# A change to a kernel

A Trainium2 kernel in Tile. Each change is traced through the code before it is run; then its result is given, and at the end why.

## The kernel

This version passes the check below. Parts that the changes do not touch are left out, as marked.

~~~python
import math
from contextlib import ExitStack
import concourse.bass as bass
import concourse.tile as tile
from concourse import mybir
from concourse.masks import make_identity, make_upper_triangular
from concourse._compat import with_exitstack
F32 = mybir.dt.float32
I32 = mybir.dt.int32
U8 = mybir.dt.uint8
AF = mybir.ActivationFunctionType
ALU = mybir.AluOpType
AX = mybir.AxisListType
PSUM = bass.MemoryType.PSUM
DRAM = bass.MemoryType.DRAM
P = 128
EPS = 1e-5
NEG = 1e30
TOP_K = 8
EARLY = 6
ER = 2
CUT = 11
FIXED = (
# ... lines 24 to 28 left out
SPARE = 1024
def most_extra(tokens: int, experts: int) -> int:
    pairs, least = tokens * TOP_K, min(t * q for t, q in FIXED)
    return max(
        min(m * -(-(tokens - least) // P), (pairs - m * least + m * (P - 1)) // P)
        for m in range(1, experts + 1)
    )
@with_exitstack
def kernel_body(
    ctx: ExitStack,
    tc: tile.TileContext,
    x: bass.AP,
# ... lines 41 to 62 left out
):
    nc = tc.nc
    B, S, D = x.shape
    M = cn.shape[1]
    FF = w_up_t.shape[1]
    E, MI, _ = w_dn.shape
    NT = B * S
    NTT = NT // P
    TPB = S // P
    DC = D // P
    MC = M // P
    FC = FF // P
    NX = most_extra(NT, E)
    LS = NT + 272
    IL = -(-(E * LS + P) // SPARE) * SPARE
    XW = D + E
    xf = x.rearrange("b s d -> (b s) d")
    of = out.rearrange("b s d -> (b s) d")
    const = ctx.enter_context(tc.tile_pool(name="const", bufs=1))
    small = ctx.enter_context(tc.tile_pool(name="small", bufs=8))
    layers = ctx.enter_context(ExitStack())
    lay = layers.enter_context(tc.tile_pool(name="lay", bufs=1))
    dram = ctx.enter_context(tc.tile_pool(name="dram", bufs=1, space=DRAM))
    xn_d = dram.tile([NT + SPARE, XW], F32, name="xn_d")
    xa_d = dram.tile([CUT * P + P, XW], F32, name="xa_d")
    acc_d = dram.tile([NT + SPARE, D], F32, name="acc_d")
    il_d = dram.tile([IL, 1], I32, name="il_d")
    xe_d = dram.tile([1, NX], I32, name="xe_d")
    xi_d = dram.tile([P, NX], I32, name="xi_d")
    hot_d = dram.tile([NX, E], F32, name="hot_d")
    ident = const.tile([P, P], F32, name="ident")
    make_identity(nc, ident)
    ones = const.tile([P, P], F32, name="ones")
    nc.vector.memset(ones, 1.0)
    eps_t = const.tile([P, 1], F32, name="eps_t")
    nc.vector.memset(eps_t, EPS)
    x_sb = lay.tile([P, NTT, D], F32, name="x_sb")
    def load_x(b):
        nc.sync.dma_start(
            out=x_sb[:, b * TPB : (b + 1) * TPB, :],
            in_=xf[b * S : (b + 1) * S, :].rearrange("(c p) d -> p c d", p=P),
        )
    def ln_stats(src):
        st = small.tile([P, 6], F32, tag="st", name="st")
        nc.vector.bn_stats(st, src)
        mv = small.tile([P, 2], F32, tag="mv", name="mv")
        nc.vector.bn_aggr(mv, st)
        sd = small.tile([P, 1], F32, tag="sd", name="sd")
        nc.scalar.activation(sd, mv[:, 1:2], AF.Sqrt, bias=eps_t)
        rstd = small.tile([P, 1], F32, tag="rstd", name="rstd")
        nc.vector.reciprocal(rstd, sd)
        nmr = small.tile([P, 1], F32, tag="nmr", name="nmr")
        nc.vector.scalar_tensor_tensor(
            out=nmr, in0=mv[:, 0:1], scalar=-1.0, in1=rstd, op0=ALU.mult, op1=ALU.mult
        )
        return mv[:, 0:1], rstd, nmr
    def normalize(dst, src):
        _, rstd, nmr = ln_stats(src)
        nc.scalar.activation(dst, src, AF.Identity, bias=nmr, scale=rstd)
    def transpose_to(ps_pool, src, dst):
        n = src.shape[1] // P
        ps = ps_pool.tile([P, 512], F32, tag="tr", name="tr")
        for c in range(n):
            nc.tensor.transpose(
                ps[:, c * P : (c + 1) * P], src[:, c * P : (c + 1) * P], ident
            )
        nc.scalar.copy(dst, ps[:, : n * P].rearrange("p (c t) -> p c t", t=P))
    with tc.tile_pool(name="ffw", bufs=1) as ffw, tc.tile_pool(
        name="fwork", bufs=2
    ) as fwork, tc.tile_pool(name="fh", bufs=3) as fh, tc.tile_pool(
        name="xt", bufs=2
    ) as xt_p, tc.tile_pool(name="ps_dn", bufs=1, space=PSUM) as ps_dn, tc.tile_pool(
        name="ps_gu", bufs=3, space=PSUM
    ) as ps_gu, tc.tile_pool(name="ps_t0", bufs=1, space=PSUM) as ps_t0:
        HS, HB = S // 2, TPB // 2
        room = x_sb[:, TPB : 2 * TPB, :]
        hid = x_sb[:, 2 * TPB : 4 * TPB, :].rearrange("p t d -> p (t d)").rearrange(
            "p (f s) -> p f s", s=HS
        )
        ys = [x_sb[:, 3 * TPB + i, :] for i in range(TPB)]
        kp = ffw.tile([1, 1], F32, name="kp")
        nc.scalar.dma_start(out=kp, in_=decay)
        load_x(0)
        def load_cn(dst, b, c0, n):
            nc.sync.dma_start(
                out=dst,
                in_=cn[b, c0 * P : (c0 + n) * P, :].rearrange("(c p) d -> p c d", p=P),
            )
        def load_square(dst, w):
            nc.sync.dma_start(out=dst, in_=w.rearrange("(c p) e -> p c e", p=P))
        cns = [xt_p.tile([P, MC // 2, D], F32, tag="xh", name="xh") for _ in range(2)]
        for h in range(2):
            load_cn(cns[h], 0, h * (MC // 2), MC // 2)
        win0 = xt_p.tile([P, DC, D], F32, tag="xt", name="xt", bufs=1)
        load_square(win0, w_in_t)
        load_square(room, w_out_t)
        wup = ffw.tile([P, DC, FF], F32, name="wup")
        wgt = ffw.tile([P, DC, FF], F32, name="wgt")
        wdn = ffw.tile([P, FC, D], F32, name="wdn")
        for h in range(2):
            cs = bass.ts(h, FC // 2)
            nc.sync.dma_start(
                out=wdn[:, cs, :],
                in_=w_down_t.rearrange("(c p) o -> p c o", p=P)[:, cs, :],
            )
        for q in range(4):
            cols = bass.ts(q, FF // 4)
            for wt, src in ((wgt, w_gate_t), (wup, w_up_t)):
                nc.sync.dma_start(
                    out=wt[:, :, cols], in_=src[:, cols].rearrange("(c p) f -> p c f", p=P)
                )
        beta_t = ffw.tile([P, D], F32, name="beta_t")
        nc.scalar.dma_start(out=beta_t, in_=beta.partition_broadcast(P))
        had = ffw.tile([P, P], F32, name="had")
        nc.scalar.dma_start(out=had, in_=hadamard)
        b_in_c = ffw.tile([P, DC], F32, name="b_in_c")
        nc.scalar.dma_start(out=b_in_c, in_=b_in.rearrange("(c p) -> p c", p=P))
        b_out_t = ffw.tile([P, D], F32, name="b_out_t")
        nc.scalar.dma_start(out=b_out_t, in_=b_out.partition_broadcast(P))
        gamma_t = ffw.tile([P, D], F32, name="gamma_t")
        nc.scalar.dma_start(out=gamma_t, in_=gamma.partition_broadcast(P))
        su_t = ffw.tile([P, D], F32, name="su_t")
        nc.scalar.dma_start(out=su_t, in_=su_ug.partition_broadcast(P))
        sud_t = ffw.tile([P, FC], F32, name="sud_t")
        nc.scalar.dma_start(out=sud_t, in_=su_dp)
        wsu_t = ffw.tile([P, 2 * FC], F32, name="wsu_t")
        nc.scalar.dma_start(out=wsu_t, in_=ws_ug)
        wsd_t = ffw.tile([P, D], F32, name="wsd_t")
        nc.scalar.dma_start(out=wsd_t, in_=ws_dp.partition_broadcast(P))
        def rstd_of(sd):
            rstd = small.tile([P, 1], F32, tag="rstd", name="rstd")
            nc.vector.reciprocal(rstd, sd)
            return rstd
        def stats(src):
            st = small.tile([P, 6], F32, tag="st", name="st")
            nc.vector.bn_stats(st, src)
            mv = small.tile([P, 2], F32, tag="mv", name="mv")
            nc.vector.bn_aggr(mv, st)
            sd = small.tile([P, 1], F32, tag="sd", name="sd")
            nc.scalar.activation(sd, mv[:, 1:2], AF.Sqrt, bias=eps_t)
            return mv, sd
        def scaled(dst, src, mv, sd):
            rstd = rstd_of(sd)
            nmr = small.tile([P, 1], F32, tag="nmr", name="nmr")
            nc.vector.scalar_tensor_tensor(
                out=nmr, in0=mv[:, 0:1], scalar=-1.0, in1=rstd, op0=ALU.mult, op1=ALU.mult
            )
            nc.scalar.activation(dst, src, AF.Identity, bias=nmr, scale=rstd)
        xts, xhs, summ = {}, {}, {}
        def normal_rows(b, ts, ys):
            got = {i: stats(x_sb[:, b * TPB + i, :]) for i in ts}
            for i in ts:
                xt = x_sb[:, b * TPB + i, :]
                scaled(ys[i], xt, *got[i])
                nc.gpsimd.tensor_add(xt, xt, beta_t)
        def rows_of(b, ts, ys):
            xs = {i: x_sb[:, b * TPB + i, :] for i in ts}
            got = {}
            for i in ts:
                nc.vector.tensor_add(ys[i], ys[i], summ[b])
                got[i] = stats(ys[i])
                yield
            for i in ts:
                mv, sd = got[i]
                nc.vector.scalar_tensor_tensor(
                    out=ys[i], in0=ys[i], scalar=mv[:, 0:1], in1=gamma_t,
                    op0=ALU.subtract, op1=ALU.mult,
                )
                nc.vector.scalar_tensor_tensor(
                    out=xs[i], in0=ys[i], scalar=rstd_of(sd), in1=xs[i],
                    op0=ALU.mult, op1=ALU.add,
                )
                got[i] = stats(xs[i])
                yield
            zs = {}
            for i in ts:
                zs[i] = fwork.tile([P, D], F32, tag="z", name="z")
                scaled(zs[i], xs[i], *got[i])
                nc.gpsimd.tensor_mul(zs[i], zs[i], su_t)
            yield
            for i in ts:
                s = fwork.tile([P, D], F32, tag="s", name="s", bufs=1)
                r = fwork.tile([P, D], F32, tag="r", name="r", bufs=1)
                half_transform(zs[i], s, r)
                if b not in xts:
                    xts[b] = xt_p.tile([P, DC, S], F32, tag="xt", name="xt", bufs=1)
                transpose_to(ps_t0, r, xts[b][:, :, i * P : (i + 1) * P])
                yield
        def half_transform(z, s, r):
            zv = z.rearrange("p (h l c) -> p h l c", h=2, l=2)
            sv = s.rearrange("p (h l c) -> p h l c", h=2, l=2)
            nc.vector.tensor_add(sv[:, :, 0, :], zv[:, :, 0, :], zv[:, :, 1, :])
            nc.vector.tensor_sub(sv[:, :, 1, :], zv[:, :, 0, :], zv[:, :, 1, :])
            H = D // 2
            nc.vector.tensor_add(r[:, :H], s[:, :H], s[:, H:])
            nc.vector.tensor_sub(r[:, H:], s[:, :H], s[:, H:])
        def prep_had(b, cols):
            if b not in xhs:
                xhs[b] = xt_p.tile([P, DC, S], F32, tag="xh", name="xh")
            for c in range(DC):
                ps = ps_gu.tile([P, 512], F32, tag="gu", name="gu")
                n = cols.stop - cols.start
                nc.tensor.matmul(ps[:, :n], had, xts[b][:, c, cols], start=True, stop=True)
                nc.scalar.copy(xhs[b][:, c, cols], ps[:, :n])
        def gate_up(b, fc, cols, h):
            n = cols.stop - cols.start
            fs = bass.ts(fc, P)
            g = ps_gu.tile([P, 512], F32, tag="gu", name="gu")
            u = ps_gu.tile([P, 512], F32, tag="gu", name="gu")
            for ps, wt in ((g, wgt), (u, wup)):
                for c in range(DC):
                    nc.tensor.matmul(
                        ps[:, :n], wt[:, c, fs], xhs[b][:, c, cols],
                        start=(c == 0), stop=(c == DC - 1),
                    )
            sg = fh.tile([P, S], F32, tag="sg", name="sg", bufs=2)
            nc.scalar.activation(
                sg[:, :n], g[:, :n], AF.Silu, scale=wsu_t[:, FC + fc : FC + fc + 1]
            )
            nc.vector.scalar_tensor_tensor(
# ... lines 283 to 285 left out
        def accumulators():
            return [
                ps_dn.tile([P, 512], F32, tag=f"dn{i}", name=f"dn{i}") for i in range(TPB)
            ]
        def down(acc, h, fc):
            for i, ps in enumerate(acc):
                nc.tensor.matmul(
                    ps[:, :D], h[:, i * P : (i + 1) * P], wdn[:, fc, :],
                    start=(fc == 0), stop=(fc == FC - 1),
                )
        def finish_rows(b, acc):
            for i, ps in enumerate(acc):
                xt = x_sb[:, b * TPB + i, :]
                y = fwork.tile([P, D], F32, tag="y", name="y")
                nc.vector.tensor_mul(y, ps[:, :D], wsd_t)
                nc.gpsimd.tensor_add(xt, xt, y)
        def prep_summary(b):
            ps = ps_t0.tile([P, 512], F32, tag="tr", name="tr")
            nc.tensor.matmul(ps[:, :D], pick[:, b - 1, :], summary, start=True, stop=True)
            summ[b] = fwork.tile([P, D], F32, tag="summ", name="summ")
            nc.vector.tensor_copy(summ[b], ps[:, :D])
        with tc.manual_schedule(engines={mybir.EngineType.PE, mybir.EngineType.DVE, mybir.EngineType.Activation}):
# ... lines 308 to 311 left out
            while n < M:
# ... lines 313 to 317 left out
                k2 = small.tile([1, 1], F32, tag="k2", name="k2")
# ... lines 319 to 321 left out
            pick = ffw.tile([B - 1, B - 1, P], F32, name="pick")
# ... lines 323 to 326 left out
            wps = ps_t0.tile([P, 512], F32, tag="tr", name="tr")
            for c in range(MC):
                nc.tensor.matmul(
                    wps[:, c : c + 1], wrow[:, c * P : (c + 1) * P], ones[0:1, 0:1],
                    start=True, stop=True,
                )
            wcol = ffw.tile([P, MC], F32, name="wcol")
            nc.vector.tensor_copy(wcol, wps[:, :MC])
            wsum = small.tile([P, 1], F32, tag="wsum", name="wsum")
            nc.vector.reduce_sum(wsum, wcol, AX.X)
            wbps = ps_gu.tile([P, 512], F32, tag="gu", name="gu")
            nc.tensor.matmul(wbps[:, 0:1], ones, wsum, start=True, stop=True)
            wbar = ffw.tile([P, 1], F32, name="wbar")
# ... lines 340 to 342 left out
            nc.vector.tensor_scalar_mul(sud_t, sud_t, 1.0 / math.sqrt(FF))
            nc.vector.tensor_mul(wsu_t[:, :FC], wsu_t[:, :FC], sud_t)
            def states_of(csum, wt, nb):
                ps = ps_gu.tile([P, 512], F32, tag="gu", name="gu")
# ... lines 347 to 352 left out
                st = small.tile([P, DC, nb], F32, tag=f"st{nb}", name="stt", bufs=1)
# ... lines 354 to 357 left out
                )
                return st
            cps = ps_t0.tile([P, 512], F32, tag="tr", name="tr")
            for c in range(DC):
                for m in range(MC):
                    nc.tensor.matmul(
                        cps[:, c : c + 1],
                        cns[m // (MC // 2)][:, m % (MC // 2), c * P : (c + 1) * P],
                        wcol[:, m : m + 1], start=(m == 0), stop=(m == MC - 1),
                    )
            csum = small.tile([P, DC, 1], F32, tag="csum", name="csum", bufs=1)
            nc.vector.tensor_copy(csum, cps[:, :DC].unsqueeze(2))
            st0 = states_of(csum, win0, 1)
            stb = fwork.tile([P, DC, P], F32, tag="z", name="z")
            nc.vector.tensor_copy(stb, st0.to_broadcast([P, DC, P]))
            sps = ps_t0.tile([P, 512], F32, tag="tr", name="tr")
            for c in range(DC):
                nc.tensor.matmul(
                    sps[:, :D], stb[:, c, :], room[:, c, :], start=(c == 0), stop=(c == DC - 1)
                )
            summ[0] = fwork.tile([P, D], F32, tag="summ", name="summ")
            nc.vector.tensor_add(summ[0], sps[:, :D], b_out_t)
            def fold(cs):
                for c in cs:
                    ps = ps_gu.tile([P, 512], F32, tag="gu", name="gu")
                    nc.tensor.matmul(ps[:, :D], had, wdn[:, c, :], start=True, stop=True)
                    nc.scalar.copy(wdn[:, c, :], ps[:, :D])
            first = rows_of(0, range(HB), ys)
            for cs in (range(4), range(4, 8), range(8, 12), range(12, 14), range(14, FC)):
                next(first)
                fold(cs)
            for _ in first:
                pass
            prep_had(0, slice(0, HS))
            def across(q, engine, t):
                W = D // 4
                a, t = wdn[:, :, bass.ts(q, W)], t.rearrange("p (c w) -> p c w", w=W)
                bit = 1
                while bit < FC:
                    av = a.rearrange("p (h l r) o -> p h l r o", l=2, r=bit)
                    tv = t.rearrange("p (h l r) o -> p h l r o", l=2, r=bit)
                    engine.tensor_add(tv[:, :, 0], av[:, :, 0], av[:, :, 1])
                    engine.tensor_sub(tv[:, :, 1], av[:, :, 0], av[:, :, 1])
                    yield
                    a, t = t, a
                    bit *= 2
            summary = ffw.tile([B - 1, D], F32, name="summary")
            def other_summaries():
                cps = ps_t0.tile([P, 512], F32, tag="tr", name="tr")
                for b in range(1, B):
                    acc = fwork.tile([P, D], F32, tag="y", name="y")
                    for c0 in range(0, MC, 2):
                        part = room[:, c0 % 4 : c0 % 4 + 2, :]
                        load_cn(part, b, c0, 2)
                        for c in range(2):
                            w = wcol[:, c0 + c : c0 + c + 1]
                            if c0 + c == 0:
                                nc.vector.tensor_scalar_mul(acc, part[:, c, :], w)
                            else:
                                nc.vector.scalar_tensor_tensor(
                                    out=acc, in0=part[:, c, :], scalar=w, in1=acc,
                                    op0=ALU.mult, op1=ALU.add,
                                )
                        yield
                    for c in range(DC):
                        j = c * (B - 1) + b - 1
                        nc.tensor.matmul(
                            cps[:, j : j + 1], acc[:, c * P : (c + 1) * P], ones[:, 0:1],
                            start=True, stop=True,
                        )
                load_square(room, w_in_t)
                csum = small.tile([P, DC, B - 1], F32, tag="csum3", name="csum3", bufs=1)
                nc.vector.tensor_copy(
                    csum, cps[:, : DC * (B - 1)].rearrange("p (c b) -> p c b", b=B - 1)
                )
                yield
                yield
                st = states_of(csum, room, B - 1)
                load_square(room, w_out_t)
                yield
                yield
                ps = ps_t0.tile([P, 512], F32, tag="tr", name="tr")
                for c in range(DC):
                    nc.tensor.matmul(
                        ps[: B - 1, :D], st[:, c, :], room[:, c, :],
                        start=(c == 0), stop=(c == DC - 1),
                    )
                nc.vector.tensor_add(summary, ps[: B - 1, :D], b_out_t[: B - 1, :])
                load_x(1)
                yield
                prep_summary(1)
                yield
                y1 = [fwork.tile([P, D], F32, tag="y", name="y") for _ in range(2)] * 2
                for ts in (range(HB), range(HB, TPB)):
                    normal_rows(1, ts, y1)
                    yield
                    yield from rows_of(1, ts, y1)
                prep_had(1, slice(0, S))
            def second_half():
                yield from rows_of(0, range(HB, TPB), ys)
                prep_had(0, slice(HS, S))
                for _ in across(3, nc.gpsimd, room.rearrange("p c d -> p (c d)")):
                    pass
                for q in range(3):
                    t = xt_p.tile([P, DC, S], F32, tag="xh", name="xh")
                    yield from across(q, nc.vector, t.rearrange("p c d -> p (c d)"))
                yield from other_summaries()
            work = second_half()
            for fc in range(FC):
                gate_up(0, fc, slice(0, HS), hid[:, fc, :])
                for _ in range(2 if fc < 4 else 1):
                    next(work)
            acc = accumulators()
            hs = {}
            def down_both(fc):
                down(acc[:HB], hid[:, fc, :], fc)
                down(acc[HB:], hs.pop(fc), fc)
            LATE = 2
            for fc in range(FC):
                if fc % 2 == 0:
                    h = fh.tile([P, S], F32, tag="h", name="h")
                hs[fc] = h[:, bass.ts(fc % 2, HS)]
                gate_up(0, fc, slice(HS, S), hs[fc])
                if fc >= LATE:
# ... lines 482 to 484 left out
            for _ in work:
                pass
            for fc in range(FC - LATE, FC):
                down_both(fc)
            finish_rows(0, acc)
        for b in range(1, B):
# ... lines 491 to 497 left out
            for fc in range(FC):
                h = fh.tile([P, S], F32, tag="h", name="h")
# ... lines 500 to 503 left out
                if more and fc in (1, 7):
                    ts = range(HB) if fc == 1 else range(HB, TPB)
                    y2 = [fwork.tile([P, D], F32, tag="y", name="y") for _ in range(2)] * 2
                    normal_rows(b + 1, ts, y2)
                    steps = rows_of(b + 1, ts, y2)
                next(steps, None)
                next(steps, None)
            down(acc, prev, FC - 1)
            if more:
                prep_had(b + 1, slice(0, S))
            finish_rows(b, acc)
    route_p = ctx.enter_context(tc.tile_pool(name="route", bufs=1, side="right"))
    K = TOP_K
    upper = route_p.tile([P, P], F32, name="upper")
    make_upper_triangular(nc, upper, 1.0, diag=False)
    ie_i = route_p.tile([P, E], I32, name="ie_i")
    nc.gpsimd.iota(ie_i, pattern=[[1, E]], base=0, channel_multiplier=0)
    ie = route_p.tile([P, E], F32, name="ie")
    nc.vector.tensor_copy(ie, ie_i)
    first = route_p.tile([P, E], F32, name="first")
# ... lines 524 to 526 left out
    tok = route_p.tile([P, NTT], I32, name="tok")
    nc.gpsimd.iota(tok, pattern=[[P, NTT]], base=0, channel_multiplier=1)
    base1 = route_p.tile([P, E], F32, name="base1")
    nc.vector.tensor_scalar(
        out=base1, in0=ie, scalar1=float(LS), scalar2=1.0, op0=ALU.mult, op1=ALU.add
    )
    nc.vector.tensor_scalar_add(base1[:, :EARLY], base1[:, :EARLY], float(ER * P))
    early1 = route_p.tile([P, E], F32, name="early1")
    nc.vector.memset(early1, 0.0)
    nc.vector.tensor_copy(early1[:, :EARLY], base1[:, :EARLY])
    xrs = [route_p.tile([P, XW], F32, name=f"xr{i}") for i in range(4)]
    for xr in xrs:
        nc.gpsimd.memset(xr, 0.0)
    for i in range(SPARE // P):
        rows = slice(NT + i * P, NT + (i + 1) * P)
# ... lines 542 to 544 left out
    fill = route_p.tile([IL // SPARE, SPARE], I32, name="fill")
    nc.gpsimd.iota(fill, pattern=[[1, SPARE]], base=NT, channel_multiplier=0)
    nc.sync.dma_start(out=il_d.rearrange("(p f) o -> p (f o)", f=SPARE), in_=fill)
    slots = route_p.tile([P, NTT * K], I32, name="slots")
    cnt = route_p.tile([P, E], F32, name="cnt")
    ew = ctx.enter_context(tc.tile_pool(name="ew", bufs=3, side="right"))
    big = ctx.enter_context(tc.tile_pool(name="big", bufs=4, side="right"))
    def fetch(e):
        gu = ew.tile([P, DC, 2 * MI], F32, tag="gu", name="gu")
        d1 = ew.tile([P, D], F32, tag="d1", name="d1")
        d2 = ew.tile([P, D], F32, tag="d2", name="d2")
        one = bass.ds(e, 1)
        nc.sync.dma_start(out=gu, in_=w_gu[one].rearrange("e p c m -> p (e c) m"))
        nc.sync.dma_start(out=d1, in_=w_dn[one, 0:P, :].rearrange("e p d -> (e p) d"))
        nc.sync.dma_start(out=d2[M2:, :], in_=w_dn[one, P:, :].rearrange("e p d -> (e p) d"))
        return gu, d1, d2
    def gather(xg, src, idx, rows):
        return nc.gpsimd.indirect_dma_start(
            out=xg,
            out_offset=None,
            in_=src[:, :],
            in_offset=bass.IndirectOffsetOnAxis(ap=idx, axis=0),
            bounds_check=rows - 1,
            oob_is_err=False,
        )
    def read_lists(dst, src):
        ins = nc.sync.dma_start(out=dst, in_=src).ins
        for s in scatters:
            tc.add_manual_dep(
                ins, s.name,
                mybir.DependencyInfo(mybir.DependencyClass.Sync, mybir.DependencyReason.DATA),
                reason="lists written",
            )
    scatters = []
    with tc.tile_pool(name="ctx2", bufs=4) as ctx2, tc.tile_pool(
        name="aw", bufs=2
    ) as aw, tc.tile_pool(name="aps_s", bufs=2, space=PSUM) as aps_s, tc.tile_pool(
        name="aps_t", bufs=2, space=PSUM
    ) as aps_t, tc.tile_pool(name="aps_o", bufs=2, space=PSUM) as aps_o:
        router_t = aw.tile([P, DC, E], F32, tag="router", name="router_t", bufs=1)
        nc.sync.dma_start(out=router_t, in_=router.rearrange("(c p) e -> p c e", p=P))
        scale = 1.0 / math.sqrt(D)
        keys, values, biases, valids = {}, {}, {}, {}
        def load_ctx(b):
            pool = (big, ctx2)[b % 2]
            keys[b] = [pool.tile([P, DC, M // 2], F32, tag="big", name="big") for _ in range(2)]
            values[b] = [pool.tile([P, MC // 2, D], F32, tag="big", name="big") for _ in range(2)]
            for h in range(2):
                half = bass.ts(h, M // 2)
                nc.sync.dma_start(
                    out=keys[b][h], in_=ct[b, :, half].rearrange("(c p) m -> p c m", p=P)
                )
            for h in range(2):
                half = bass.ts(h, M // 2)
                nc.sync.dma_start(
                    out=values[b][h], in_=cn[b, half, :].rearrange("(c p) d -> p c d", p=P)
                )
            mrow = aw.tile([P, M], U8, tag="mrow", name="mrow")
            nc.scalar.dma_start(out=mrow, in_=mask[b].partition_broadcast(P))
            biases[b] = aw.tile([P, M], F32, tag="mb", name="mb")
            nc.vector.tensor_scalar(
                out=biases[b], in0=mrow, scalar1=NEG, scalar2=-NEG, op0=ALU.mult, op1=ALU.add
            )
            valids[b] = aw.tile([P, 1], F32, tag="valid", name="valid")
            nc.vector.reduce_max(valids[b], mrow, AX.X)
# ... lines 610 to 612 left out
        def norm_q(t):
            xns[t] = aw.tile([P, D], F32, tag="xq", name="xq")
            normalize(xns[t], x_sb[:, t, :])
        def scores(t):
            b = t // TPB
            qt = aw.tile([P, DC, P], F32, tag="qt", name="qt")
            transpose_to(aps_t, xns.pop(t), qt)
            ps = aps_s.tile([P, M], F32, tag="sc", name="sc")
            for h in range(2):
                for c in range(DC):
                    nc.tensor.matmul(
                        ps[:, bass.ts(h, M // 2)], qt[:, c, :], keys[b][h][:, c, :],
                        start=(c == 0), stop=(c == DC - 1),
                    )
            s = aw.tile([P, M], F32, tag="s", name="s", bufs=3)
# ... lines 628 to 630 left out
            nmx = small.tile([P, 1], F32, tag="nmx", name="nmx")
            nc.vector.tensor_reduce(nmx, s, AX.X, ALU.max, negate=True)
            den = small.tile([P, 1], F32, tag="den", name="den")
            nc.scalar.activation(s, s, AF.Exp, bias=nmx, accum_out=den)
            rinv = small.tile([P, 1], F32, tag="rinv", name="rinv")
# ... lines 636 to 638 left out
        def readout(t):
            b = t // TPB
            s, rinv = probs.pop(t)
            pt = aw.tile([P, MC, P], F32, tag="pt", name="pt")
            for h in range(2):
                transpose_to(
                    aps_t, s[:, bass.ts(h, M // 2)], pt[:, bass.ts(h, MC // 2), :]
                )
            ps = aps_o.tile([P, 512], F32, tag="o", name="o")
            for c in range(MC):
                nc.tensor.matmul(
                    ps[:, :D], pt[:, c, :], values[b][c // (MC // 2)][:, c % (MC // 2), :],
                    start=(c == 0), stop=(c == MC - 1),
                )
            xt = x_sb[:, t, :]
            nc.vector.scalar_tensor_tensor(
                out=xt, in0=ps[:, :D], scalar=rinv, in1=xt, op0=ALU.mult, op1=ALU.add
            )
            nc.sync.dma_start(out=acc_d[t * P : (t + 1) * P, :], in_=xt)
            xr = xrs[t % len(xrs)]
            normalize(xr[:, :D], xt)
        def choose(t):
            xr = xrs[t % len(xrs)]
            rt = aw.tile([P, DC, P], F32, tag="rt", name="rt")
            transpose_to(aps_t, xr[:, :D], rt)
            ps = aps_o.tile([P, 512], F32, tag="o", name="o")
# ... lines 665 to 668 left out
            lg = aw.tile([P, E], F32, tag="lg", name="lg")
            nc.vector.tensor_copy(lg, ps[:, :E])
            top = small.tile([P, K], F32, tag="top", name="top")
            nc.vector.max(top, lg)
            nmx = small.tile([P, 1], F32, tag="nmt", name="nmt")
            nc.vector.tensor_scalar_mul(nmx, top[:, 0:1], -1.0)
            ex = aw.tile([P, E], F32, tag="ex", name="ex")
            nc.scalar.activation(ex, lg, AF.Exp, bias=nmx)
            sel = aw.tile([P, E], F32, tag="sel", name="sel", bufs=3)
            nc.vector.match_replace(sel, top, lg, -3.0e38)
            nc.vector.tensor_single_scalar(sel, sel, -2.9e38, ALU.is_lt)
            den = small.tile([P, 1], F32, tag="dent", name="dent")
# ... lines 681 to 689 left out
        def place_rows(t):
            nonlocal run
            sel = chosen.pop(t)
            ps = aps_o.tile([P, 512], F32, tag="o", name="o")
            nc.tensor.matmul(ps[:, :E], upper, sel, start=True, stop=False)
            nc.tensor.matmul(ps[:, :E], ones, run, start=False, stop=True)
            nxt = aw.tile([P, E], F32, tag="run", name="run")
            nc.vector.tensor_add(nxt, run, sel)
            run = nxt
            val = aw.tile([P, E], F32, tag="val", name="val")
            nc.vector.tensor_mul(val, ps[:, :E], sel)
            slot1 = small.tile([P, K], F32, tag="slot1", name="slot1")
            nc.vector.max(slot1, val)
            nc.vector.tensor_scalar_add(slots[:, t * K : (t + 1) * K], slot1, -1.0)
            for k in range(K):
                j = t * K + k
                ins = nc.gpsimd.indirect_dma_start(
                    out=il_d[:, :],
                    out_offset=bass.IndirectOffsetOnAxis(ap=slots[:, j : j + 1], axis=0),
# ... lines 709 to 717 left out
        def start_early():
            nonlocal run
            ps = aps_o.tile([P, 512], F32, tag="o", name="o")
            nc.tensor.matmul(ps[:, :E], ones, run, start=True, stop=True)
            nxt = aw.tile([P, E], F32, tag="run", name="run")
            nc.vector.tensor_tensor(nxt, ps[:, :E], early1, ALU.max)
            run = aw.tile([P, E], F32, tag="run", name="run")
            nc.vector.tensor_scalar_mul(run, nxt, 1.0 / P)
            ids = route_p.tile([P, EARLY, ER], I32, name="ids")
            read_lists(
                ids,
                il_d[: EARLY * LS, :]
                .rearrange("(e n) o -> e n o", n=LS)[:, : ER * P, :]
                .rearrange("e (p c) o -> p e (c o)", c=ER),
            )
            near = route_p.tile([P, EARLY, ER], I32, name="near")
            nc.vector.tensor_scalar_min(near, ids, float(CUT * P))
            early.extend((ids[:, e, :], near[:, e, :]) for e in range(EARLY))
        def early_rows(e):
            xg = big.tile([P, ER, XW], F32, tag="big", name="big")
            for c in range(ER):
                gather(xg[:, c, :], xa_d, early[e][1][:, c : c + 1], CUT * P + P)
            early_xg[e] = xg
        load_ctx(0)
        for step in range(NTT + 4):
# ... lines 743 to 756 left out
            if step - 4 == CUT:
                with tc.issue_after(scatters[-1]):
                    for e in range(4):
                        early_rows(e)
        ps = aps_o.tile([P, 512], F32, tag="o", name="o")
# ... lines 762 to 765 left out
    TM = max(t for t, _ in FIXED)
    with tc.tile_pool(name="er", bufs=3, reuse_waits="tile") as er, tc.tile_pool(
        name="ei", bufs=2, reuse_waits="tile"
    ) as ei, tc.tile_pool(
        name="eps_g", bufs=2, space=PSUM, reuse_waits="tile"
    ) as eps_g, tc.tile_pool(
        name="eps_t", bufs=2, space=PSUM, reuse_waits="tile"
    ) as eps_t, tc.tile_pool(
        name="eps_d", bufs=4, space=PSUM, reuse_waits="tile"
    ) as eps_d, tc.tile_pool(name="rw", bufs=1, reuse_waits="tile") as rw:
        square = [P, E, E]
        def outer(v):
            return v.unsqueeze(2).to_broadcast(square)
        def inner(v):
            return v.unsqueeze(1).to_broadcast(square)
        key = rw.tile([P, E], F32, name="key")
        nc.vector.scalar_tensor_tensor(
            out=key, in0=cnt, scalar=float(E), in1=ie, op0=ALU.mult, op1=ALU.subtract
        )
        sq = rw.tile(square, F32, name="sq")
        nc.vector.tensor_tensor(sq, inner(key), outer(key), ALU.is_gt)
        rank = rw.tile([P, E], F32, name="rank")
        nc.vector.reduce_sum(rank, sq, AX.X)
        hot = rw.tile(square, F32, name="hot")
        nc.vector.tensor_tensor(hot, inner(rank), outer(ie), ALU.is_equal)
        def by_rank(name, v, dtype=F32, scale=1.0, shift=0.0):
            nc.vector.tensor_mul(sq, hot, inner(v))
            f = rw.tile([P, E], F32, name=f"{name}_f")
            nc.vector.reduce_sum(f, sq, AX.X)
            if dtype == F32:
                return f
            i = rw.tile([P, E], dtype, name=name)
            nc.vector.tensor_scalar_add(i, f, shift)
            return i
        order_i = by_rank("order", ie, I32)
        start_i = by_rank("start", base1, I32, shift=-1.0)
        def number(tile_, r, top):
            reg = nc.sync.alloc_register(f"r{tile_.name}{r}")
            tc.keep_in_program_order(
                nc.sync.load(reg, tile_[0:1, r : r + 1], bass_reorder=False)
            )
            return nc.sync.snap(reg, donate=True, min_val=0, max_val=top)
        def copy(i, dst, ps):
            if i % 2:
                nc.vector.tensor_copy(dst, ps)
            else:
                nc.scalar.copy(dst, ps)
        def turn(xg, t0, nt, q):
            xgt = ei.tile([P, DC, 512], F32, tag="xgt", name="xgt")
            for c in range(DC):
                ps = eps_t.tile([P, 512], F32, tag="tr", name="tr")
                for h in range(nt):
                    nc.tensor.transpose(
                        ps[:, h * q : (h + 1) * q],
                        xg[:q, t0 + h, c * P : (c + 1) * P],
                        ident[:q, :q],
                    )
                copy(c, xgt[:, c, : nt * q], ps[:, : nt * q])
            return xgt
        def gate_up(gu, xgt, nt, q):
            n = nt * q
            h1 = ei.tile([P, 512], F32, tag="h1", name="h1")
            h2 = ei.tile([P, 512], F32, tag="h2", name="h2")
            sg = ei.tile([P, 512], F32, tag="sg", name="sg")
            ps = []
            for k in range(3):
                p = eps_g.tile([P, 512], F32, tag="g", name="g")
# ... lines 833 to 841 left out
                else:
                    s2 = ei.tile([P, 512], F32, tag="s2", name="s2")
                    nc.scalar.activation(s2[M2:, :n], p[:M2, :n], AF.Silu)
                    for o in range(min(2, nt)):
                        def odd(v):
                            return v.rearrange("p (t q) -> p t q", q=q)[:, o::2, :]
# ... lines 848 to 852 left out
        def down(h1, h2, nt, q, d1, d2):
            ps = [eps_d.tile([P, 512], F32, tag="dn", name="dn") for _ in range(nt)]
            for i, p in enumerate(ps):
                nc.tensor.matmul(p[:q, :D], h1[:, bass.ts(i, q)], d1, start=True, stop=False)
            for i, p in enumerate(ps):
                half = LOW if i % 2 else UP
                nc.tensor.matmul(
                    p[:q, :D], h2[half, bass.ts(i, q)], d2[half, :], start=False, stop=True
                )
            return ps
        def finish(i, ps, y, weight):
            if i % 2:
                nc.vector.tensor_scalar_mul(y, ps, weight)
            else:
                nc.scalar.activation(y, ps, AF.Copy, scale=weight)
        adds = [[]]
        def add_rows(y, idx):
# ... lines 870 to 882 left out
            if len(adds) > 1:
                for s in adds[-2]:
                    tc.add_manual_dep(
# ... lines 886 to 892 left out
        UP, LOW = slice(M2, P), slice(0, M2)
        def weights_of(xg, one, nt, q):
            w8 = er.tile([P, TM, E], F32, tag="w8", name="w8", bufs=1)
            w = er.tile([P, TM], F32, tag="w", name="w")
            nc.vector.tensor_mul(
                w8[:q, :nt, :], xg[:q, :nt, D:], one[:q].unsqueeze(1).to_broadcast([q, nt, E])
            )
            nc.vector.reduce_sum(w[:q, :nt], w8[:q, :nt, :], AX.X)
            return w
        class Early:
            nt, q = ER, P
            def __init__(self, e):
                self.e = e
            def load_list(self):
                pass
            def load_rows(self):
                if self.e not in early_xg:
                    early_rows(self.e)
                self.xg, self.ids = early_xg[self.e], early[self.e][0]
            def load_weights(self):
                self.wt = fetch(self.e)
            def weights(self):
                return self.xg[:, :, D + self.e]
        class Fixed:
            def __init__(self, r, nt, q):
                self.r, self.nt, self.q = r, nt, q
            def load_list(self):
                nt, q = self.nt, self.q
                at = number(start_i, self.r, (E - 1) * LS)
                self.ids = er.tile([P, TM], I32, tag="ids", name="ids", bufs=8)
                read_lists(
                    self.ids[:q, :nt],
                    il_d[bass.ds(at, nt * q), :].rearrange("(p c) o -> p (c o)", c=nt),
                )
            def load_rows(self):
                nt, q = self.nt, self.q
                self.xg = er.tile([P, TM, XW], F32, tag="xg", name="xg")
                for c in range(nt):
                    gather(self.xg[:q, c, :], xn_d, self.ids[:q, c : c + 1], NT + SPARE)
            def load_weights(self):
                self.wt = fetch(number(order_i, self.r, E - 1))
            def weights(self):
                return weights_of(self.xg, hot[:, self.r, :], self.nt, self.q)
        def turned(x, t0, nt):
            return turn(x.xg, t0, nt, x.q)
        def output(x, t0, nt, h1, h2, w):
            q = x.q
            ps = down(h1, h2, nt, q, x.wt[1], x.wt[2])
            y = er.tile([P, 4, D], F32, tag="y", name="y")
            for i in range(nt):
                finish(i, ps[i][:q, :D], y[:q, i, :], w[:q, t0 + i : t0 + i + 1])
            for i in range(nt):
                add_rows(y[:q, i, :], x.ids[:q, t0 + i : t0 + i + 1])
# ... lines 946 to 953 left out
        for k in range(len(work)):
            r = k - EARLY
            rows_at[max(-1, k - 3 if 0 <= r < 3 else k - 2)].append(k)
        def start(k):
            for j in ((0, 1) if k < 0 else (k + 2,)):
                if j < len(work):
                    work[j].load_weights()
            if 0 < k + LISTS < len(work):
                work[k + LISTS].load_list()
            for j in rows_at[k]:
                work[j].load_rows()
        LISTS = 4
        start(-1)
        xgt = turned(work[0], *parts[0][1:])
        for i, (k, t0, nt) in enumerate(parts):
# ... lines 969 to 975 left out
            h1, h2, mul = hs
            with tc.issue_after(mul):
                if t0 == 0:
                    w = x.weights()
# ... lines 980 to 984 left out
        most = rw.tile([P, E], F32, name="most")
        for r, (nt, q) in enumerate(FIXED):
            nc.gpsimd.memset(most[:, r : r + 1], float(nt * q))
        n_f = rw.tile([P, E], F32, name="n_f")
        nc.vector.tensor_sub(n_f, by_rank("rows", cnt), most)
        n_i = rw.tile([P, E], I32, name="n_i")
# ... lines 991 to 995 left out
        nx_f = rw.tile([P, 1], F32, name="nx_f")
        nc.vector.reduce_sum(nx_f, n_f, AX.X)
        nx_i = rw.tile([1, 1], I32, name="nx_i")
        nc.vector.tensor_copy(nx_i, nx_f[0:1])
        nx = nc.values_load(nx_i[0:1, 0:1], min_val=0, max_val=NX)
        with tc.If(nx > 0):
            xe_i, xi = rw.tile([1, NX], I32, name="xe_i"), rw.tile([P, NX], I32, name="xi")
            with tc.tile_pool(name="rx", bufs=1) as rx:
                ends, step = n_f, 1
                while step < E:
                    nxt = rx.tile([P, E], F32, name=f"ends{step}")
# ... lines 1007 to 1009 left out
                ix_i = rx.tile([P, NX], I32, name="ix_i")
                nc.gpsimd.iota(ix_i, pattern=[[1, NX]], base=0, channel_multiplier=0)
                ix = rx.tile([P, NX], F32, name="ix")
                nc.vector.tensor_copy(ix, ix_i)
                pi = rx.tile([P, 1], I32, name="pi")
                nc.gpsimd.iota(pi, pattern=[[0, 1]], base=0, channel_multiplier=1)
                pf = rx.tile([P, 1], F32, name="pf")
                nc.vector.tensor_copy(pf, pi)
                order_f = rx.tile([P, E], F32, name="order_f")
                nc.vector.tensor_copy(order_f, order_i)
                first_r = rx.tile([P, E], F32, name="first_r")
                nc.vector.tensor_copy(first_r, start_i)
                nc.vector.tensor_add(first_r, first_r, most)
                ex = rx.tile([P, NX], F32, name="ex")
                at = rx.tile([P, NX], F32, name="at")
                row = rx.tile([P, NX], F32, name="row")
                for n0 in range(0, NX, 64):
                    ns = slice(n0, min(n0 + 64, NX))
                    shape = [P, ns.stop - n0, E]
                    def by_tile(v):
                        return v[:, ns].unsqueeze(2).to_broadcast(shape)
                    def by_expert(v):
                        return v.unsqueeze(1).to_broadcast(shape)
                    tab = big.tile(shape, F32, tag="big", name="big")
                    one = big.tile(shape, F32, tag="big", name="big")
                    nc.vector.tensor_tensor(tab, by_tile(ix), by_expert(ends), ALU.is_ge)
                    nc.vector.reduce_sum(ex[:, ns], tab, AX.X)
                    nc.vector.tensor_mul(tab, tab, by_expert(n_f))
                    nc.vector.reduce_sum(at[:, ns], tab, AX.X)
                    nc.vector.tensor_tensor(one, by_tile(ex), by_expert(ie), ALU.is_equal)
                    nc.vector.tensor_mul(tab, one, by_expert(first_r))
                    nc.vector.reduce_sum(row[:, ns], tab, AX.X)
                    nc.vector.tensor_mul(tab, one, by_expert(order_f))
                    nc.vector.reduce_sum(ex[:, ns], tab, AX.X)
                    nc.vector.tensor_tensor(one, by_tile(ex), by_expert(ie), ALU.is_equal)
                    nc.sync.dma_start(
                        out=hot_d[ns, :].rearrange("(o n) e -> o n e", o=1), in_=one[0:1]
                    )
                nc.vector.tensor_sub(at, ix, at)
# ... lines 1049 to 1055 left out
            with tc.For_i(0, nx, 1) as i:
                one = bass.ds(i, 1)
                e_t = er.tile([1, 1], I32, tag="e_t", name="e_t", bufs=1)
                nc.sync.dma_start(out=e_t, in_=xe_d[:, one])
                row = er.tile([P, 1], I32, tag="row", name="row", bufs=1)
                nc.sync.dma_start(out=row, in_=xi_d[:, one])
                hot_t = er.tile([P, E], F32, tag="hot", name="hot", bufs=1)
                nc.sync.dma_start(
                    out=hot_t, in_=hot_d[one, :].rearrange("o e -> (o e)").partition_broadcast(P)
                )
                ids = er.tile([P, 1], I32, tag="ids1", name="ids1", bufs=1)
# ... lines 1067 to 1070 left out
                x.xg = er.tile([P, TM, XW], F32, tag="xg", name="xg")
                gather(x.xg[:, 0, :], xn_d, ids, NT + SPARE)
                hs = gate_up(x.wt[0], turned(x, 0, 1), 1, P)
                output(x, 0, 1, *hs[:2], weights_of(x.xg, hot_t, 1, P))
                adds.append([])
    nc.sync.dma_start(
# ... lines 1077 to 1079 left out
_OUTS = [((4, 512, 512), "float32")]
def _laid_out(inputs):
    import numpy as np
    a = {k: np.asarray(v) for k, v in inputs.items()}
    def cols(v):
        return v.reshape(-1, P).T
    gp, up = a["L1_ffn_gate_proj"], a["L1_ffn_up_proj"]
    e, d, _ = gp.shape
    gu = np.concatenate([gp[:, :, :P], up[:, :, :P], gp[:, :, P:], up[:, :, P:]], axis=2)
    gu = gu.reshape(e, d // P, P, -1).transpose(0, 2, 1, 3)
# ... lines 1090 to 1115 left out
    }
    return {k: np.ascontiguousarray(v) for k, v in laid.items()}
def kernel(**inputs):
    import numpy as _np
# ... lines 1120 to 1123 left out
    for name, a in _laid_out(inputs).items():
        arrays[f"in_{name}_dram"] = a
        args.append(
            nc.dram_tensor(
# ... lines 1128 to 1130 left out
    for i, (shape, dtype) in enumerate(_OUTS):
        dt = mybir.dt.from_np(_np.dtype(dtype))
        args.append(nc.dram_tensor(f"out_{i}_dram", shape, dt, kind="ExternalOutput").ap())
# ... lines 1134 to 1139 left out
~~~

## The check

Each version is built for the chip and then run in the instruction-level simulator with its race detector on. The run must end, and the outputs must be finite and agree with the reference within bounds. A version can fail by a data race, a semaphore race, a deadlock, NaN or inf, wrong values, a read of memory that it has not written, or a refusal by the build. The simulator fills memory that was never written with NaN and refuses most reads of bytes that still belong to an earlier tile. Tile gives a tile its slot at its first write; tiles of one tag take their slots in the order in which the code first writes them, while other ready work may be reordered; a deadlock over slots is found when the kernel is built.

## Change 1, to the kernel above

~~~diff
--- before.py
+++ after.py
@@ -80,6 +80,7 @@
     of = out.rearrange("b s d -> (b s) d")
     const = ctx.enter_context(tc.tile_pool(name="const", bufs=1))
     small = ctx.enter_context(tc.tile_pool(name="small", bufs=8))
+    big = ctx.enter_context(tc.tile_pool(name="big", bufs=1))
     layers = ctx.enter_context(ExitStack())
     lay = layers.enter_context(tc.tile_pool(name="lay", bufs=1))
     dram = ctx.enter_context(tc.tile_pool(name="dram", bufs=1, space=DRAM))
@@ -130,11 +131,13 @@
     with tc.tile_pool(name="ffw", bufs=1) as ffw, tc.tile_pool(
         name="fwork", bufs=2
     ) as fwork, tc.tile_pool(name="fh", bufs=3) as fh, tc.tile_pool(
-        name="xt", bufs=2
-    ) as xt_p, tc.tile_pool(name="ps_dn", bufs=1, space=PSUM) as ps_dn, tc.tile_pool(
+        name="ps_dn", bufs=1, space=PSUM
+    ) as ps_dn, tc.tile_pool(
         name="ps_gu", bufs=3, space=PSUM
     ) as ps_gu, tc.tile_pool(name="ps_t0", bufs=1, space=PSUM) as ps_t0:
         HS, HB = S // 2, TPB // 2
+        def wide(i, n, w):
+            return big.tile([P, n, w], F32, tag=f"big{i}", name=f"big{i}")
         room = x_sb[:, TPB : 2 * TPB, :]
         hid = x_sb[:, 2 * TPB : 4 * TPB, :].rearrange("p t d -> p (t d)").rearrange(
             "p (f s) -> p f s", s=HS
@@ -150,10 +153,10 @@
             )
         def load_square(dst, w):
             nc.sync.dma_start(out=dst, in_=w.rearrange("(c p) e -> p c e", p=P))
-        cns = [xt_p.tile([P, MC // 2, D], F32, tag="xh", name="xh") for _ in range(2)]
+        cns = [wide(i, MC // 2, D) for i in range(2)]
         for h in range(2):
             load_cn(cns[h], 0, h * (MC // 2), MC // 2)
-        win0 = xt_p.tile([P, DC, D], F32, tag="xt", name="xt", bufs=1)
+        win0 = wide(2, DC, D)
         load_square(win0, w_in_t)
         load_square(room, w_out_t)
         wup = ffw.tile([P, DC, FF], F32, name="wup")
@@ -245,7 +248,7 @@
                 r = fwork.tile([P, D], F32, tag="r", name="r", bufs=1)
                 half_transform(zs[i], s, r)
                 if b not in xts:
-                    xts[b] = xt_p.tile([P, DC, S], F32, tag="xt", name="xt", bufs=1)
+                    xts[b] = wide(2, DC, S)
                 transpose_to(ps_t0, r, xts[b][:, :, i * P : (i + 1) * P])
                 yield
         def half_transform(z, s, r):
@@ -258,7 +261,7 @@
             nc.vector.tensor_sub(r[:, H:], s[:, :H], s[:, H:])
         def prep_had(b, cols):
             if b not in xhs:
-                xhs[b] = xt_p.tile([P, DC, S], F32, tag="xh", name="xh")
+                xhs[b] = wide(b % 2, DC, S)
             for c in range(DC):
                 ps = ps_gu.tile([P, 512], F32, tag="gu", name="gu")
                 n = cols.stop - cols.start
@@ -391,7 +394,7 @@
             prep_had(0, slice(0, HS))
             def across(q, engine, t):
                 W = D // 4
-                a, t = wdn[:, :, bass.ts(q, W)], t.rearrange("p (c w) -> p c w", w=W)
+                a = wdn[:, :, bass.ts(q, W)]
                 bit = 1
                 while bit < FC:
                     av = a.rearrange("p (h l r) o -> p h l r o", l=2, r=bit)
@@ -456,11 +459,11 @@
             def second_half():
                 yield from rows_of(0, range(HB, TPB), ys)
                 prep_had(0, slice(HS, S))
-                for _ in across(3, nc.gpsimd, room.rearrange("p c d -> p (c d)")):
+                for _ in across(3, nc.gpsimd, room.rearrange("p c (l w) -> p (c l) w", l=4)):
                     pass
                 for q in range(3):
-                    t = xt_p.tile([P, DC, S], F32, tag="xh", name="xh")
-                    yield from across(q, nc.vector, t.rearrange("p c d -> p (c d)"))
+                    t = wide(1, FC, D // 4)
+                    yield from across(q, nc.vector, t)
                 yield from other_summaries()
             work = second_half()
             for fc in range(FC):
@@ -547,8 +550,8 @@
     nc.sync.dma_start(out=il_d.rearrange("(p f) o -> p (f o)", f=SPARE), in_=fill)
     slots = route_p.tile([P, NTT * K], I32, name="slots")
     cnt = route_p.tile([P, E], F32, name="cnt")
+    big3 = ctx.enter_context(tc.tile_pool(name="big3", bufs=1, side="right"))
     ew = ctx.enter_context(tc.tile_pool(name="ew", bufs=3, side="right"))
-    big = ctx.enter_context(tc.tile_pool(name="big", bufs=4, side="right"))
     def fetch(e):
         gu = ew.tile([P, DC, 2 * MI], F32, tag="gu", name="gu")
         d1 = ew.tile([P, D], F32, tag="d1", name="d1")
@@ -576,7 +579,7 @@
                 reason="lists written",
             )
     scatters = []
-    with tc.tile_pool(name="ctx2", bufs=4) as ctx2, tc.tile_pool(
+    with tc.tile_pool(name="ctx2", bufs=1) as ctx2, tc.tile_pool(
         name="aw", bufs=2
     ) as aw, tc.tile_pool(name="aps_s", bufs=2, space=PSUM) as aps_s, tc.tile_pool(
         name="aps_t", bufs=2, space=PSUM
@@ -586,9 +589,12 @@
         scale = 1.0 / math.sqrt(D)
         keys, values, biases, valids = {}, {}, {}, {}
         def load_ctx(b):
-            pool = (big, ctx2)[b % 2]
-            keys[b] = [pool.tile([P, DC, M // 2], F32, tag="big", name="big") for _ in range(2)]
-            values[b] = [pool.tile([P, MC // 2, D], F32, tag="big", name="big") for _ in range(2)]
+            def half_of(i, n, w):
+                pool = ctx2 if b % 2 else big3 if i == 3 else big
+                i = (2, 0, 1, 3)[i]
+                return pool.tile([P, n, w], F32, tag=f"big{i}", name=f"big{i}")
+            keys[b] = [half_of(i, DC, M // 2) for i in range(2)]
+            values[b] = [half_of(2 + i, MC // 2, D) for i in range(2)]
             for h in range(2):
                 half = bass.ts(h, M // 2)
                 nc.sync.dma_start(
@@ -734,7 +740,9 @@
             nc.vector.tensor_scalar_min(near, ids, float(CUT * P))
             early.extend((ids[:, e, :], near[:, e, :]) for e in range(EARLY))
         def early_rows(e):
-            xg = big.tile([P, ER, XW], F32, tag="big", name="big")
+            i = (2, 0, 1, 3)[e % 4]
+            pool = big3 if i == 3 else big
+            xg = pool.tile([P, ER, XW], F32, tag=f"big{i}", name=f"big{i}")
             for c in range(ER):
                 gather(xg[:, c, :], xa_d, early[e][1][:, c : c + 1], CUT * P + P)
             early_xg[e] = xg
@@ -1030,8 +1038,8 @@
                         return v[:, ns].unsqueeze(2).to_broadcast(shape)
                     def by_expert(v):
                         return v.unsqueeze(1).to_broadcast(shape)
-                    tab = big.tile(shape, F32, tag="big", name="big")
-                    one = big.tile(shape, F32, tag="big", name="big")
+                    tab = big.tile(shape, F32, tag="big0", name="big0")
+                    one = big.tile(shape, F32, tag="big1", name="big1")
                     nc.vector.tensor_tensor(tab, by_tile(ix), by_expert(ends), ALU.is_ge)
                     nc.vector.reduce_sum(ex[:, ns], tab, AX.X)
                     nc.vector.tensor_mul(tab, tab, by_expert(n_f))
~~~

### Trace

1. Hunks in order.
- A pool `big`, bufs=1, opens before `lay` and lives for the whole kernel.
- `xt_p` is removed; helper `wide` makes tiles of tags `big0`, `big1`, `big2`, one slot each.
- `cns` move from `xh` (2 slots) to `big0`, `big1`; `win0` from `xt` to `big2`.
- `xts[b]` goes to `big2`; `xhs[b]` to `big{b % 2}`.
- `across` takes `t` already shaped; `room` gets the view `"p c (l w) -> p (c l) w"`, the scratch becomes `wide(1, FC, D // 4)`.
- The right-side `big` (bufs=4) becomes `big3` (bufs=1), opened before `ew`.
- `ctx2` goes to bufs=1, with four tags.
- `half_of` and `early_rows` map index i to tag `(2, 0, 1, 3)[i]`.
- `tab`, `one` go to `big0`, `big1`.

2. Sizes. B=4, S=D=512, so TPB=4, DC=4, NTT=16, HS=256. `hid` spans 8·512 = 4096 elements, /256 = 16 = FC. `aps_s` has 2 slots of [P, M], `aps_t` and `aps_o` 2 banks each, leaving 4 banks, so M ≤ 1024; `values` halves and `load_square(room, ...)` fit M=1024, MC=8. Each `wide` tile is 2048 fp32 = 8192 B. `xg` is ER·XW·4 = 2·(512+E)·4, 4352 B for E=32. `tab` is 64·E·4 = 8192 B for E=32. E itself is not printed.

3. Shapes in `across`. Old: `t` flat 2048, cut as `(c w)` with w=128, giving [P, 16, 128]. New scratch: [P, FC=16, 128], identical. `room` is [P, 4, 512], contiguous per partition; `(c l) w` with l=4 gives index (c·4+l)·128+w, the same bytes in the same order. bit runs 1, 2, 4, 8: four swaps, so the result ends in `wdn`. The scratch is written in full at bit=1 (`tv[:, :, 0]`, `tv[:, :, 1]`) before it is read at bit=2. Engines and memories are unchanged, SBUF only for GpSimd.

4. Tag `big2` in the FFN phase: `win0`, `xts[0]`, `xts[1]`, `xts[2]`, `xts[3]`. One slot, as `xt` had. `win0` is last read in `states_of(csum, win0, 1)` (partly left out), called before `rows_of(0, ...)`. `xts[0]` is last read by `prep_had(0, slice(HS, S))`, before `other_summaries` creates `xts[1]`. Later ones are read by `prep_had(b + 1, ...)` before the next batch's rows. Each reader precedes the next first write.

5. Tag `big0`: `cns[0]`, `xhs[0]`, `xhs[2]`. `cns[0]` is read by the `cps` matmuls, ahead of `prep_had(0, slice(0, HS))`. Does `xhs[2]` wait on a reader behind it? `xhs[0]` is last read by `gate_up(0, 15, slice(HS, S), ...)`; `xhs[2]` is first written in `prep_had(2, ...)` at the end of b=1. The reader is long past.

6. Tag `big1`: `cns[1]`, three scratch tiles, `xhs[1]`, `xhs[3]`. In the old rotation `xhs[0]` held one `xh` slot through both gate_up loops, so the three scratch tiles and `xhs[1]` already followed each other in the single free slot. New order: scratch q=0 waits for the `cns[1]` matmuls; q=1 waits for q=0's last DVE read at bit=8, which is traced earlier on DVE; q=2 likewise. `xhs[1]` is written by `nc.scalar.copy` in `prep_had(1, slice(0, S))`, the last act of `other_summaries`, after `across(2)` has ended. `xhs[3]` is written at the end of b=2, and `xhs[1]` is last read in b=1's gate_up calls. No write under `manual_schedule` waits on something traced after it.

7. Handover to attention. `half_of` tests `i == 3` before the remap, and the map fixes 3, so pool and tag agree: b=0 gives keys[0]→`big2`, keys[1]→`big0`, values[0]→`big1`, values[1]→`big3` in pool `big3`. The loads now wait: `big2` on `prep_had(3)` reading `xts[3]`, `big0` on b=2's gate_up, `big1` on b=3's gate_up reading `xhs[3]`. All are traced earlier and depend on nothing in attention. Because the pool persists, these are ordinary tag releases. An early DMA into `big2` during b=3's FFN touches no live tile.

8. Attention rotation. b=1 uses `ctx2` tags big2, big0, big1, big3: four 8192 B slots, as before. b=2 takes each tag after the same role of b=0; b=3 after b=1. The old order of four slots paired keys[2][0] with keys[0][0] and so on, in creation order, so each new tile waits on the tile of its own role: keys on `scores(3)`, values on `readout(3)`. The position of `load_ctx(b)` lies in lines 743 to 756, left out. Parity alternation means b=2's slots belong to batch 0, tiles 0 to 3.

9. Early rows. `step - 4 == CUT` is step 15. e=0..3 map to `big2`, `big0`, `big1`, `big3`, held by batch 2's keys and values, tiles 8 to 11. With placement at offset 4 after norm, scores and readout of tile 11 fall at steps below 15, so the releases are traced before the gathers; the offsets are in the left-out lines, and the four tiles waited on are exactly the four the old rotation waited on. `xg[:, c, :]` is written for c=0,1 before use.

10. e=4, 5. e % 4 = 0, 1 gives `big2`, `big0`: e=4 waits on xg of e=0, e=5 on xg of e=1. `rows_at`: k=4 has r=−2, so it loads at `start(2)`; k=5 at `start(3)`. Readers of xg0 are `turned` and `finish` through `self.xg[:, :, D + self.e]`, all in item 0's part, two items earlier. With four old slots the fifth tile also needed xg0's release. A fixed slot is no stricter here, since items finish in order 0, 1, 2.

11. `tc.If(nx > 0)`. `tab` follows xg of e=5 in `big0`, `one` follows xg of e=2 in `big1`; both are finished before the block. Trip n0=0: `tab` written by `is_ge`, `one` by `is_equal`, then `one[0:1]` is DMA'd to `hot_d`. Trip n0=64: new `tab` waits for the last `reduce_sum(ex[:, ns], tab, ...)`; new `one` waits for the `hot_d` DMA, which depends only on the previous `one`. With one slot each the trips serialise, with no cycle. The pool is outside the If, as the old `big` was.

12. Space. FFN phase: three slots of 8192 B replace `xh` 2×8192 plus `xt` 8192, equal if `tab` is at most 8192 B. A tag is sized to its largest tile: at E=64 `tab` would be 16384 B and `big0`, `big1` would grow the FFN phase by 16 KiB. Old attention at E=64 would hold `big` 64 KiB, `ctx2` 32, `x_sb` 32, plus `ew`, `aw`; the total cannot be formed from printed lines. Later phases: old four slots of max(8192, `tab`); new three on the left plus `big3` 8192 B, never more. `big` opens before `lay`, so closing `layers` keeps stack order on the left; `big3` sits on the right before `ew`.

13. Weighing. No race, stale read, shape fault or slot cycle follows from the printed lines. The open points are the size of E in step 12 and the left-out schedule in steps 8 and 9, where the dependency pairs match by role. The riskiest new access is the `keys[0][0]` DMA into `big2`, which reuses `xts[3]`'s slot; it is closed by the shared tag in `pool.tile([P, n, w], F32, tag=f"big{i}", ...)`, which makes it wait on `prep_had`'s reads. The forecast is a pass, with a space refusal the next most likely outcome.

Verdict before the run: it passes the check (chance of passing: 82 in 100).

### Result

The version passed the check.

## Why change 1 passed

A near version deadlocked:

~~~text
DeadlockException: Deadlock detected!
Tile big_9624 (needed by I-9629, InstTensorTensor from kernel.py::1045) is waiting for a slot of tag 'big' (without tag= or offset=, a tile's tag is its name) of pool 'big' (bufs=1); all of that tag's slots are held by big_9623.
If the tiles on a line above must be live at the same time, raise bufs= for their tag or give some of them another tag.
  line 1140, in kernel: with tile.TileContext(nc) as tc:
~~~

From that version to this one:

~~~diff
--- before.py
+++ after.py
@@ -741,5 +741,7 @@
             early.extend((ids[:, e, :], near[:, e, :]) for e in range(EARLY))
         def early_rows(e):
-            xg = big.tile([P, ER, XW], F32, tag="big", name="big")
+            i = (2, 0, 1, 3)[e % 4]
+            pool = big3 if i == 3 else big
+            xg = pool.tile([P, ER, XW], F32, tag=f"big{i}", name=f"big{i}")
             for c in range(ER):
                 gather(xg[:, c, :], xa_d, early[e][1][:, c : c + 1], CUT * P + P)
@@ -1037,6 +1039,6 @@
                     def by_expert(v):
                         return v.unsqueeze(1).to_broadcast(shape)
-                    tab = big.tile(shape, F32, tag="big", name="big")
-                    one = big.tile(shape, F32, tag="big", name="big")
+                    tab = big.tile(shape, F32, tag="big0", name="big0")
+                    one = big.tile(shape, F32, tag="big1", name="big1")
                     nc.vector.tensor_tensor(tab, by_tile(ix), by_expert(ends), ALU.is_ge)
                     nc.vector.reduce_sum(ex[:, ns], tab, AX.X)
~~~

The weakest point is the pool line `big = ctx.enter_context(tc.tile_pool(name="big", bufs=1))`. Each tag now has one slot, so two tiles that are live together cannot share a tag. The rule comes from the message: such tiles need more `bufs=` or another tag.

`tab` and `one` are live together. `tab` is written by `ALU.is_ge`, `one` is then written by `ALU.is_equal`, and `nc.vector.tensor_mul(tab, one, by_expert(first_r))` needs both.

In the near version both carried `tag="big"`. An InstTensorTensor, I-9629, waited for a slot for big_9624 while big_9623 held the only one. These are `one` and `tab`: counted from the hunk that starts at line 1037, line 1045 of the near version is `nc.vector.tensor_tensor(one, by_tile(ex), by_expert(ie), ALU.is_equal)`, the first write of `one`. The holder cannot be released before the `tensor_mul` that reads `one`, so the build found a cycle and gave no program.

The lines `tag="big0"` and `tag="big1"` give each tile its own slot. In the kernel before the change both lines also said `tag="big"`, and `bufs=4` protected them.

The `early_rows` hunk spreads the four `xg` tiles of `for e in range(4)` over `big2`, `big0`, `big1` and `big3`. The message does not name those tiles, and no run of a version with only that hunk reverted is shown.

On a chip. No chip run of this version is shown, and a pass in the simulator leaves that open.

The trace in hindsight. Step 11 decided it: `tab` and `one` sit in separate one-slot tags with no cycle between trips.

Step 2 is right in "leaving 4 banks, so M ≤ 1024". `aps_t` and `aps_o` take 2 banks each, 4 remain for 2 slots, which is 2 banks or 1024 fp32 each; the bound holds, but M=1024 and E=32 were assumed, not printed.

Step 10 is loose in "all in item 0's part": the loop that calls `turned` is partly left out.

Steps 4, 8, 9 and 10 rested on left-out lines, and step 11 assumed a second trip (NX above 64). The build and the simulator run settle the space doubt of step 12 and the slot order in steps 8 to 10.

To carry over. When a pool's `bufs` drops to 1 or tiles move to other tags, list every pair of tiles that one instruction uses together, and check that each has its own tag or slot.
